# Overlapping consecutive edge-batch scatters, with a carry from the first tile of one batch into the last tile of the next

A Trainium2 kernel in raw Bass, reviewed for correctness before it was run.

## The reference

~~~python
import numpy as np
import jax
import jax.numpy as jnp
def _softmax(x, axis=-1):
    return jax.nn.softmax(x, axis=axis)
def _gelu(x):
    return jax.nn.gelu(x, approximate=True)
def _silu(x):
    return jax.nn.silu(x)
def _sigmoid(x):
    return jax.nn.sigmoid(x)
def _layernorm(x, axis=-1, eps=1e-05):
    m = jnp.mean(x, axis=axis, keepdims=True)
    v = jnp.var(x, axis=axis, keepdims=True)
    return (x - m) / jnp.sqrt(v + eps)
def _scatter_add(tgt, idx, src, axis=0):
    return tgt.at[idx].add(src)
def _segment_sum(src, seg, n):
    return jax.ops.segment_sum(src, seg, n)
kernel_name = 'mk_gnn_preln_d1_gnn_r64_02fad3'
def setup_inputs(seed: int=0):
    np.random.seed(seed)
    _w = jnp.asarray
    def _rec_inputs():
        import jax
        import jax.numpy as jnp
        _gk = jax.random.key(seed)
        x = -0.000929 + 1 * jax.random.normal(jax.random.fold_in(_gk, 1), (100000, 32), jnp.float32)
        src = jax.random.randint(jax.random.fold_in(_gk, 2), (25000,), 0, 100000, jnp.int32)
        dst = jax.random.randint(jax.random.fold_in(_gk, 3), (25000,), 0, 100000, jnp.int32)
        _o = jnp.argsort(dst, stable=True)
        src = src[_o]
        dst = dst[_o]
        edge_attr_4 = 0.00086875 + 0.999764 * jax.random.normal(jax.random.fold_in(_gk, 11), (25000, 4), jnp.float32)
        edge_attr_8 = jax.random.uniform(jax.random.fold_in(_gk, 12), (25000, 8), jnp.float32, 0.0, 1)
        return (x, src, dst, edge_attr_4, edge_attr_8)
    x, src, dst, edge_attr_4, edge_attr_8 = _rec_inputs()
    def _L0_gnn_setup():
        import jax, jax.numpy as jnp
        import numpy as np
        N = 512
        E = 8192
        MUL = 8
        NB = 8
        HR = 64
        NTP = 4 * MUL * MUL
        AVG_NEI = 16.0
        INV_SQRT3 = 1.0 / np.sqrt(3.0)
        ALPHA = 1.0 / np.sqrt(2.0 * MUL)
        key = jax.random.key(seed)
        ks = jax.random.split(key, 12)
        h = jax.random.normal(ks[0], (N, 4 * MUL), jnp.float32)
        edge_index = jax.random.randint(ks[1], (2, E), 0, N)
        edge_sh = jax.random.normal(ks[2], (E, 4), jnp.float32)
        edge_radial = jax.random.uniform(ks[3], (E, NB), jnp.float32)
        def lin(k, fi, fo):
            return (jax.random.normal(k, (fi, fo), jnp.float32) / np.sqrt(fi)).astype(jnp.float32)
        W1 = lin(ks[4], NB, HR)
        b1 = jnp.zeros((HR,), jnp.float32)
        W2 = lin(ks[5], HR, HR)
        b2 = jnp.zeros((HR,), jnp.float32)
        W3 = lin(ks[6], HR, NTP)
        b3 = jnp.zeros((NTP,), jnp.float32)
        Ws = jax.random.normal(ks[7], (MUL, MUL), jnp.float32)
        Wv = jax.random.normal(ks[8], (MUL, MUL), jnp.float32)
        return dict(h=h, edge_index=edge_index, edge_sh=edge_sh, edge_radial=edge_radial, n_atoms=N, W1=W1, b1=b1, W2=W2, b2=b2, W3=W3, b3=b3, Ws=Ws, Wv=Wv)
    _L0_gnn_all = _L0_gnn_setup()
    _L0_gnn_in = {k: v for k, v in _L0_gnn_all.items() if k in ('W1', 'b1', 'W2', 'b2', 'W3', 'b3', 'Ws', 'Wv')}
    del _L0_gnn_all
    return {'x': x, 'src': src, 'dst': dst, 'edge_attr_4': edge_attr_4, 'edge_attr_8': edge_attr_8, 'L0_gnn_W1': _L0_gnn_in['W1'], 'L0_gnn_b1': _L0_gnn_in['b1'], 'L0_gnn_W2': _L0_gnn_in['W2'], 'L0_gnn_b2': _L0_gnn_in['b2'], 'L0_gnn_W3': _L0_gnn_in['W3'], 'L0_gnn_b3': _L0_gnn_in['b3'], 'L0_gnn_Ws': _L0_gnn_in['Ws'], 'L0_gnn_Wv': _L0_gnn_in['Wv']}
def reference(x, src, dst, edge_attr_4, edge_attr_8, L0_gnn_W1, L0_gnn_b1, L0_gnn_W2, L0_gnn_b2, L0_gnn_W3, L0_gnn_b3, L0_gnn_Ws, L0_gnn_Wv):
    import jax
    import jax.numpy as jnp
    def _L0_gnn_ref(h, edge_index, edge_sh, edge_radial, n_atoms, W1, b1, W2, b2, W3, b3, Ws, Wv):
        import jax, jax.numpy as jnp
        import numpy as np
        N = 512
        E = 8192
        MUL = 8
        NB = 8
        HR = 64
        NTP = 4 * MUL * MUL
        AVG_NEI = 16.0
        INV_SQRT3 = 1.0 / np.sqrt(3.0)
        ALPHA = 1.0 / np.sqrt(2.0 * MUL)
        src, dst = (edge_index[0], edge_index[1])
        x = jax.nn.silu(edge_radial @ W1 + b1)
        x = jax.nn.silu(x @ W2 + b2)
        tpw = x @ W3 + b3
        P = MUL * MUL
        W00 = tpw[:, 0 * P:1 * P].reshape(-1, MUL, MUL)
        W110 = tpw[:, 1 * P:2 * P].reshape(-1, MUL, MUL)
        W01 = tpw[:, 2 * P:3 * P].reshape(-1, MUL, MUL)
        W10 = tpw[:, 3 * P:4 * P].reshape(-1, MUL, MUL)
        hs = h[:, :MUL]
        hv = h[:, MUL:].reshape(-1, MUL, 3)
        hs_e = hs[src]
        hv_e = hv[src]
        sh0 = edge_sh[:, 0]
        sh1 = edge_sh[:, 1:4]
        m0 = ALPHA * (jnp.einsum('eu,euw->ew', hs_e * sh0[:, None], W00) + INV_SQRT3 * jnp.einsum('eui,ei,euw->ew', hv_e, sh1, W110))
        m1 = ALPHA * (jnp.einsum('eu,ei,euw->ewi', hs_e, sh1, W01) + jnp.einsum('eui,euw->ewi', hv_e * sh0[:, None, None], W10))
        messages = jnp.concatenate([m0, m1.reshape(-1, 3 * MUL)], axis=-1)
        agg = jax.ops.segment_sum(messages, dst, num_segments=n_atoms) / np.sqrt(AVG_NEI)
        self0 = hs @ Ws / np.sqrt(MUL)
        self1 = jnp.einsum('nui,uw->nwi', hv, Wv) / np.sqrt(MUL)
        h_self = jnp.concatenate([self0, self1.reshape(-1, 3 * MUL)], axis=-1)
        return h_self + agg
    edge_index = jnp.stack([src, dst])
    h = jnp.maximum(_layernorm(x, axis=-1), 0.0)
    x = x + _L0_gnn_ref(h, edge_index, edge_attr_4, edge_attr_8, 100000, L0_gnn_W1, L0_gnn_b1, L0_gnn_W2, L0_gnn_b2, L0_gnn_W3, L0_gnn_b3, L0_gnn_Ws, L0_gnn_Wv)
    return x
_drawn_inputs = setup_inputs
def setup_inputs(seed=0):
    import zlib
    import numpy as np
    out = dict(_drawn_inputs(seed))
    spreads = {'L0_gnn_b1': (0.0, 0.8), 'L0_gnn_b2': (0.0, 2.0), 'L0_gnn_b3': (0.0, 2.0)}
    factors = {'edge_attr_4': 3.787,
     'edge_attr_8': 8.0,
     'L0_gnn_W1': 4.731,
     'L0_gnn_W2': 4.337,
     'L0_gnn_W3': 3.972,
     'L0_gnn_Ws': 8.0,
     'L0_gnn_Wv': 6.018}
    for name, (base, spread) in spreads.items():
        noise = np.random.default_rng([zlib.crc32(name.encode()), seed]).standard_normal(out[name].shape)
        drawn = base * np.exp(spread * noise) if base else spread * noise
        out[name] = jnp.asarray(drawn.astype(out[name].dtype))
    for name, factor in factors.items():
        out[name] = (out[name] * factor).astype(out[name].dtype)
    return out
~~~

## The kernel before

This version passed the check below.

Parts that the change does not touch are left out, as marked.

~~~python
import numpy as np
import concourse.bass as bass
from concourse import mybir
from contextlib import ExitStack
def gnn_layer(nc, x, src, dst, edge_sh, edge_radial, W1, b1, W2, b2, W3, b3, Ws, Wv, out):
    f32, bf16, i32 = mybir.dt.float32, mybir.dt.bfloat16, mybir.dt.int32
    ALU = mybir.AluOpType
    ACT = mybir.ActivationFunctionType
    X = mybir.AxisListType.X
    ds = bass.ds
    P = 128
    N, D = x.shape
    E = src.shape[0]
    MUL = Ws.shape[0]
    NB, HR = W1.shape
    NTP = W3.shape[1]
    EPS = 1e-5
    SCALE = float(1.0 / np.sqrt(2.0 * MUL) / np.sqrt(16.0))
    INV_SQRT3 = float(1.0 / np.sqrt(3.0))
    SELF = float(1.0 / np.sqrt(MUL))
    R = 16
    FULL = N // (P * R)
    CH = [(c * P * R, P, R) for c in range(FULL)]
# ... lines 24 to 28 left out
    NCH = len(CH)
    XS = 8
    DBODY = 8
    DLOOP = FULL // DBODY
    T = E // P
    TAIL = E - T * P
    UT, BT = 8, 4
    NU = T // UT
    NQ = 2 * NU + 1
    assert T + 1 == NU * UT + BT and TAIL > 0
    EARLY = NU // 2
    assert EARLY * 4 == FULL
    GT, GM, GL = 10, 17, 5
    GF = EARLY * GT + GM
    assert GF + GL * (NU // 2 - 1) + BT == T + 1
    DR = D + 1
    BW = BT * P
    HL = (NU // 2 - 2) // 2
    NS = 4
# ... lines 48 to 53 left out
    with ctx:
        def sb(name, shape, dt=f32):
            return ctx.enter_context(nc.sbuf_tensor(name, shape, dt))
        def sem(name):
            return ctx.enter_context(nc.semaphore(name))
# ... lines 59 to 105 left out
        x1 = sb("x1", [P, 4 * P])
        x2 = sb("x2", [P, 2, 4 * P])
        coef = sb("coef", [P, 2, UT, 6 * MUL])
        dotp = sb("dotp", [P, UT * 3 * MUL])
        prod = sb("prod", [P, BT, 6 * 64])
        red = sb("red", [P, BT, 4, MUL])
        outer = sb("outer", [P, BT, 3 * MUL])
        msg = sb("msg", [P, 2, BT, DR])
        dcol = sb("dcol", [P, NS, BT])
        dsq = sb("dsq", [P, BT * BW])
        eq = sb("eq", [P, 2, BT * BW])
        lcnt = sb("lcnt", [P, NS, BT])
        dmt_all = sb("dmt_all", [P, T + 1])
        first = sb("first", [P, BT])
        idx_f = sb("idx_f", [P, BT])
        idx_i = sb("idx_i", [P, NS, BT], i32)
        sums = sb("sums", [P, NS, BT * DR])
        ps = ctx.enter_context(nc.psum_tensor("ps", [P, 8 * 512], f32))
        def bank(b, n=1):
            return ps[:, b * 512:(b + n) * 512]
        psXT = [bank(0), bank(1)]
        psXC = [bank(2), bank(3)]
        psY = [bank(4), bank(5)]
        psV = [bank(6)[:, 0:R], bank(6)[:, R:2 * R]]
        psTP = [bank(0, 2), bank(2, 2)]
        psMLP = bank(7)
        psER = bank(6)[:, 0:P]
        psDT = bank(4)
        psSUM = bank(5)[:, 0:BT * DR]
        names = """selfw_zero zeroed w_loaded selfw_loaded selfw_scaled selfw_placed pool_const dve_const b3_split b3_placed
            spare_stored landed dst_pad dst_loaded dst_cast sh_loaded
            xsum_done xc_done xT_ready xT_copied xc_ready rs_done v_ready y_ready std_done rstd_done y_used o_done
            gsum_done gc_done gsq_done gvar_done gstd_done grstd_done h_done
            erT_ready erT_copied l1_ready x1_done l2_ready x2_done
            dot_done coef_done tp_ready prod_done red_done outer_done msg_done
            dcol_done dT_ready sq_done eq_done first_done idxf_done idx_done
            sum_ready sums_done scattered erlast_loaded dve_zero b3_scaled""".split()
        s = {n: sem(n) for n in names}
        x_loaded = [sem(f"x_loaded{i}") for i in range(XS)]
        stored = [sem(f"stored{i}") for i in range(XS)]
        src_loaded, src_pad, srclast_loaded = sem("src_loaded"), sem("src_pad"), sem("srclast_loaded")
        gathered = [sem(f"gathered{i}") for i in range(3)]
        er_loaded = [sem(f"er_loaded{i}") for i in range(2)]
        def rows(ap, c, base):
            _, p, r = CH[min(base, NCH - 1)]
            r0 = c * (P * R) if base < FULL else CH[base][0]
            return ap[ds(r0, p * r), :].rearrange("(p r) d -> p (r d)", p=p), p, r * D
        def unit_first(n):
            return GF + (n - EARLY - 1) * GL
        def unit_slot(odd):
            return 1 if odd else 2
        def unit_count(half, odd):
            return half * GL + (EARLY // 2 * GT + GL if odd else GL)
        block = ctx.enter_context(nc.Block())
        @block.sync
        def _(sp):
# ... lines 162 to 207 left out
            load_er(1, 1)
            sp.dma_start(er[2][:, 0:lt * NB], er_main[:, NU * UT * NB:T * NB]).then_inc(s["erlast_loaded"], 16)
            sp.dma_start(er[2][0:TAIL, lt * NB:(lt + 1) * NB], edge_radial[T * P:E, :]).then_inc(s["erlast_loaded"], 16)
            sp.dma_start(sh_all[0:TAIL, T * 4:T * 4 + 4], edge_sh[T * P:E, :]).then_inc(s["sh_loaded"], 16)
            sp.wait_ge(src_pad, 1)
# ... lines 213 to 243 left out
        def _(pool):
            pool.memset(ident[:, :], 0.0).then_inc(s["pool_const"], 1)
            pool.wait_ge(s["pool_const"], 1)
            pool.affine_select(out=ident[:, :], in_=ident[:, :], compare_op=ALU.not_equal, fill=1.0, base=0,
                               pattern=[[-1, P]], channel_multiplier=1).then_inc(s["pool_const"], 1)
            def gather(t, i, slot):
                pool.indirect_dma_start(xg[slot][:, i * D:(i + 1) * D], None, x,
                                        bass.IndirectOffsetOnAxis(ap=src_all[:, t:t + 1], axis=0))\
                    .then_inc(gathered[slot], 16)
            pool.wait_ge(src_loaded, 16)
            for n in range(EARLY):
                if n >= 2:
                    pool.wait_ge(s["gc_done"], n - 1)
                for i in range(GT):
                    gather(n * GT + i, i, n % 2)
                if n == 1:
                    pool.iota(rank_w[:, :], pattern=[[1, 1]], base=(127 + 63) << 23, channel_multiplier=-(1 << 23))\
                        .then_inc(s["pool_const"], 1)
                    pool.iota(trash_i[:, :], pattern=[[P, BT]], base=N, channel_multiplier=1).then_inc(s["pool_const"], 1)
                    pool.iota(dst_i[:, T:T + 1], pattern=[[1, 1]], base=N + (BT - 1) * P, channel_multiplier=1)\
                        .then_inc(s["dst_pad"], 1)
            pool.wait_ge(s["gc_done"], EARLY - 1)
            for i in range(GM):
                gather(EARLY * GT + i, i, 0)
            for i in range(GL):
                gather(GF + i, i, 2)
            pool.wait_ge(s["gc_done"], EARLY)
            for i in range(GL):
                gather(GF + GL + i, i, 1)
            def scatter(q, k):
                pool.wait_ge(s["idx_done"], q + 1)
                if k != 0:
                    pool.wait_ge(s["scattered"], q * 16 * BT)
                pool.nop(nofuse=True).then_inc(s["landed"], 1)
                for a in range(BT):
                    pool.indirect_dma_start(out, bass.IndirectOffsetOnAxis(ap=idx_i[:, k % NS, a:a + 1], axis=0),
                                            sums[:, k % NS, a * DR:a * DR + D], None, compute_op=ALU.add)\
                        .then_inc(s["scattered"], 16)
            def edge_pass(v):
                n, slot = EARLY + 3 + v, unit_slot(v % 2)
                t0 = unit_first(n)
                tiles = max(0, min(GL, T + 1 - t0))
                if tiles > 0:
                    if t0 + tiles > T:
                        pool.wait_ge(srclast_loaded, 16)
                    pool.wait_ge(s["gc_done"], n - 1)
                for k in range(4):
                    for i in range(k * tiles // 4, (k + 1) * tiles // 4):
                        gather(t0 + i, i, slot)
                    scatter(4 * v + k, 4 * v + k)
            for k in range(XS):
                pool.wait_ge(stored[k], 16 * len(range(k, NCH, XS)))
            pool.wait_ge(s["spare_stored"], 16)
            for v in range(NU // 2):
                edge_pass(v)
            scatter(NQ - 1, NQ - 1)
            pool.wait_ge(s["scattered"], NQ * 16 * BT)
        @block.scalar
        def _(act):
            def copy_xT(c, base):
                _, p, r = CH[base]
                n = r // 4 * P if base >= FULL else R * D
                act.wait_ge(s["xT_ready"], c + 1)
                if base >= 4:
                    act.wait_ge(s["xc_ready"], c - 3)
                act.activation(xTs[:, base // 2 % 2, 0:n], psXT[0][:, 0:n], ACT.Copy).then_inc(s["xT_copied"], 2)
            def relu_square(c, base):
                _, p, r = CH[base]
                n = r // 4 * P if base >= FULL else R * D
                if base % 2 == 0:
                    act.wait_ge(s["xc_ready"], c + 1)
                    centred = psXC[base // 2 % 2]
                else:
                    act.wait_ge(s["xT_ready"], c + 1)
                    centred = psXT[1]
                if base >= 2:
                    act.wait_ge(s["y_ready"], c - 1)
                if p < P:
                    n = p
                act.activation(sqT[:, base % 2, 0:n], centred[:, 0:n], ACT.Square)
                act.activation(rT[:, base % 2, 0:n], centred[:, 0:n], ACT.Relu).then_inc(s["rs_done"], 1)
            def node_std(c, base):
                _, p, r = CH[base]
# ... lines 327 to 329 left out
                act.activation(nstd[0:p, base % 2, 0:r], psV[base % 2][0:p, 0:r], ACT.Sqrt,
                               bias=epscol[0:p, :]).then_inc(s["std_done"], 1)
            def feat_square(n, w):
                act.wait_ge(s["gc_done"], n + 1)
                act.activation(gsq[:, 0:w * D], gc[:, 0:w * D], ACT.Square).then_inc(s["gsq_done"], 1)
            def feat_std(n, w):
                act.wait_ge(s["gvar_done"], n + 1)
                act.activation(gstd[:, 0:w], gvar[:, 0:w], ACT.Sqrt, bias=epscol[:, :], scale=1.0 / D)\
                   .then_inc(s["gstd_done"], 1)
            act.wait_ge(s["dve_const"], 1)
            act.activation(table_warm[:, :], epscol[:, :], ACT.Sqrt)
            def mlp_in(u, k):
                act.wait_ge(s["erT_ready"], u + 1)
                if k > 0:
                    act.wait_ge(s["l1_ready"], u)
                act.activation(erT[:, :], psER if k > 0 else psMLP[:, 0:P], ACT.Copy).then_inc(s["erT_copied"], 1)
            def mlp_one(u, k, w=4 * P):
                act.wait_ge(s["l1_ready"], u + 1)
                if k > 0:
                    act.wait_ge(s["l2_ready"], u)
                act.activation(x1[:, 0:w], psMLP[:, 0:w], ACT.Silu, bias=b1col[:, :]).then_inc(s["x1_done"], 1)
            def mlp_two(u, k, w=4 * P):
                act.wait_ge(s["l2_ready"], u + 1)
                if k > 1:
                    act.wait_ge(s["tp_ready"], 2 * u - 2)
                act.activation(x2[:, k % 2, 0:w], psMLP[:, 0:w], ACT.Silu, bias=b2col[:, :]).then_inc(s["x2_done"], 1)
            def dst_col(q, k):
                if k >= NS:
                    act.wait_ge(s["sq_done"], q - NS + 1)
                act.activation(dcol[:, k % NS, :], dst_f[:, ds(q * BT, BT)], ACT.Copy).then_inc(s["dcol_done"], 1)
            def node_step(c, base, i):
                if base < NCH and base % 2 == 0:
                    copy_xT(c, base)
                if 1 <= base <= NCH:
                    relu_square(c - 1, base - 1)
                if 2 <= base <= NCH + 1:
                    node_std(c - 2, base - 2)
                if 4 <= base < FULL:
                    n = 2 * i + base % 8 // 4 - 1
                    if base % 4 == 1:
                        feat_square(n, GT)
# ... lines 371 to 393 left out
            for c in range(FULL, NCH + 2):
                node_step(c, c, DLOOP)
            def copy_sums(q, k):
                act.wait_ge(s["sum_ready"], q + 1)
                if k >= NS:
                    act.wait_ge(s["landed"], q - NS + 2)
                act.activation(sums[:, k % NS, :], psSUM, ACT.Copy).then_inc(s["sums_done"], 1)
            def dst_square(q, k):
                act.wait_ge(s["dT_ready"], q + 1)
                act.wait_ge(s["dcol_done"], q + 1)
                if k >= 1:
                    act.wait_ge(s["eq_done"], q)
                for b in range(BT):
                    m = act.activation(dsq[:, b * BW:b * BW + (BT - b) * P], psDT[:, b * P:BW], ACT.Square,
                                       bias=dcol[:, k % NS, b:b + 1], scale=-1.0)
                m.then_inc(s["sq_done"], 1)
            def dst_equal(q, k):
                act.wait_ge(s["sq_done"], q + 1)
                if k >= 2:
                    act.wait_ge(s["sum_ready"], q - 1)
                if k >= NS:
                    act.wait_ge(s["idx_done"], q - NS + 1)
                e = eq[:, k % 2, :]
                act.activation(e.rearrange("p (b n) -> p b n", b=BT)[:, :, 0:P],
                               dsq[:, :].rearrange("p (b n) -> p b n", b=BT)[:, :, 0:P], ACT.Relu,
                               bias=onecol[:, :], scale=-4.0)
                for b in range(BT - 1):
                    o = slice(b * BW + P, b * BW + (BT - b) * P)
                    m = act.activation(e[:, o], dsq[:, o], ACT.Relu, bias=onecol[:, :], scale=-4.0,
                                       accum_out=lcnt[:, k % NS, b:b + 1])
                m.then_inc(s["eq_done"], 1)
            feat_std(EARLY, GM)
            act.wait_ge(s["w_loaded"], 16 * (2 + 8 + UT))
            mlp_one(0, 0)
            mlp_in(1, 1)
            mlp_two(0, 0)
            dst_square(0, 0)
            mlp_one(1, 1)
            dst_equal(0, 0)
            mlp_two(1, 1)
            def edge_pass(v, first, last):
                n = EARLY + 1 + v
                for h in range(2):
                    u, k = 2 * v + h, (h if first else h + 4)
                    q, kq = 2 * u, 2 * k
                    end = last and h == 1
                    if not end:
                        mlp_in(u + 2, k + 2)
                    if not (first and h == 0):
                        copy_sums(q - 1, kq - 1)
                    dst_square(q + 1, kq + 1)
                    if h == 0 and not first:
                        feat_std(n - 1, GL)
                    if not end:
                        mlp_one(u + 2, k + 2, 2 * P if last else 4 * P)
                        dst_col(q + 3, kq + 3)
                    dst_equal(q + 1, kq + 1)
                    if h == 1:
                        feat_square(n, BT if last else GL)
                    copy_sums(q, kq)
                    dst_square(q + 2, kq + 2)
                    if not end:
                        mlp_two(u + 2, k + 2, 2 * P if last else 4 * P)
                        dst_col(q + 4, kq + 4)
                    dst_equal(q + 2, kq + 2)
# ... lines 459 to 466 left out
        def _(pe):
# ... lines 468 to 511 left out
            def er_turn(u, k, slot, loads):
                if slot < 2:
                    pe.wait_ge(er_loaded[slot], 16 * loads)
                else:
                    pe.wait_ge(s["erlast_loaded"], 32)
                if k > 0:
                    pe.wait_ge(s["erT_copied"], u)
# ... lines 519 to 548 left out
            def dst_rows(q, k):
                pe.wait_ge(s["dcol_done"], q + 1)
                if k >= 1:
                    pe.wait_ge(s["sq_done"], q)
                else:
                    pe.wait_ge(s["y_used"], NCH - 1)
                for b in range(BT):
                    m = pe.transpose(psDT[:, b * P:(b + 1) * P], dcol[:, k % NS, b:b + 1].to_broadcast([P, P]), ident[:, :])
                m.then_inc(s["dT_ready"], 1)
            def node_step(c, base):
                if base < NCH:
                    transposes(c, base)
                if 1 <= base <= NCH and base % 2 == 1:
                    centre(c - 1, base - 1)
                if 2 <= base <= NCH + 1:
# ... lines 564 to 578 left out
                    node_step(i * DBODY + k, k + DBODY)
            for c in range(FULL, NCH + 2):
                node_step(c, c)
            def sum_batch(q, k):
                pe.wait_ge(s["msg_done"], q + 1)
                pe.wait_ge(s["eq_done"], q + 1)
                if k >= 1:
                    pe.wait_ge(s["sums_done"], q)
                for a in range(BT):
                    for b in [a] + list(range(a)):
                        o, n = b * BW + (a - b) * P, (DR if b == a else D)
                        m = pe.matmul(psSUM[:, a * DR:a * DR + n], eq[:, k % 2, o:o + P], msg[:, k % 2, b, 0:n],
                                      start=(b == a), stop=(b == a - 1 or a == 0))
                m.then_inc(s["sum_ready"], 1)
            er_turn(1, 1, 1, 1)
            layer2(0, 0)
            dst_rows(0, 0)
            pe.wait_ge(s["b3_placed"], 32)
            layer3(0, 0, 0)
            layer1(1, 1)
            layer2(1, 1)
            def edge_pass(v, first, last):
                for h in range(2):
                    u, k = 2 * v + h, (h if first else h + 4)
                    q, kq = 2 * u, 2 * k
                    end = last and h == 1
                    layer3(q + 1, kq + 1, u)
                    dst_rows(q + 1, kq + 1)
                    if not end:
                        er_turn(u + 2, k + 2, 2 if last else h, v + 2)
                    if not (first and h == 0):
                        sum_batch(q - 1, kq - 1)
                    if not end:
                        layer1(u + 2, k + 2, 2 if last else 4)
                    layer3(q + 2, kq + 2, u + 1)
                    dst_rows(q + 2, kq + 2)
                    sum_batch(q, kq)
                    if not end:
                        layer2(u + 2, k + 2, 2 if last else 4)
            edge_pass(0, True, False)
            with pe.Fori(1, NU // 2 - 1) as v:
                edge_pass(v, False, False)
            edge_pass(NU // 2 - 1, False, True)
            sum_batch(NQ - 2, NQ - 2)
            sum_batch(NQ - 1, NQ - 1)
        @block.vector
        def _(dve):
            dve.memset(onecol[:, :], 1.0)
            dve.memset(epscol[:, :], EPS).then_inc(s["dve_const"], 1)
            dve.memset(wself32[:, :], 0.0)
# ... lines 629 to 638 left out
            dve.memset(center[:, :], 0.0)
            dve.memset(ones3[:, :], 0.0).then_inc(s["dve_zero"], 1)
            dve.wait_ge(s["dve_zero"], 1)
            dve.memset(ones3[0:3, :], 1.0)
            for g in range(4):
                dve.memset(ones_g[g * D:(g + 1) * D, g:g + 1], 1.0 / D)
                m = dve.memset(center[g * D:(g + 1) * D, g * D:(g + 1) * D], -1.0 / D)
            m.then_inc(s["dve_zero"], 1)
            dve.wait_ge(s["dve_zero"], 2)
            dve.wait_ge(s["pool_const"], 2)
            dve.tensor_tensor(center[:, :], center[:, :], ident[:, :], ALU.add).then_inc(s["dve_const"], 1)
            def scale_weights():
                dve.wait_ge(s["w_loaded"], 16 * (2 + 8 + UT))
                for w in (w3blk, b3f):
# ... lines 653 to 655 left out
                    m = dve.tensor_scalar(v[:, :, MUL * MUL:2 * MUL * MUL], v[:, :, MUL * MUL:2 * MUL * MUL],
                                          SCALE * INV_SQRT3, None, ALU.mult)
                    m.then_inc(s["b3_scaled"], 1)
                dve.wait_ge(s["b3_scaled"], 2)
                dve.tensor_copy(b3rows[0:1, :], b3f[:, :]).then_inc(s["b3_scaled"], 1)
                dve.wait_ge(s["b3_scaled"], 3)
                dve.tensor_tensor(b3f[:, :], b3f[:, :], b3rows[0:1, :], ALU.subtract).then_inc(s["b3_scaled"], 1)
                dve.wait_ge(s["b3_scaled"], 4)
                dve.tensor_copy(b3mid[:, :], b3f[:, :]).then_inc(s["b3_scaled"], 1)
                dve.wait_ge(s["b3_scaled"], 5)
                dve.tensor_tensor(b3r[:, :], b3f[:, :], b3mid[:, :], ALU.subtract).then_inc(s["b3_scaled"], 1)
                dve.wait_ge(s["b3_scaled"], 6)
                dve.tensor_copy(b3lo[:, :], b3r[:, :]).then_inc(s["b3_split"], 1)
            def row_sums(c, base):
                _, p, r = CH[base]
                dve.wait_ge(x_loaded[base % XS], loaded_count(c, base))
                dve.tensor_reduce(nsum[0:p, base // 2 % 2, 0:r], xin[0:p, base % XS, 0:r * D].rearrange("p (r d) -> p r d", d=D),
                                  X, ALU.add).then_inc(s["xsum_done"], 2)
            def centre_rows(c, base):
                _, p, r = CH[base]
# ... lines 676 to 679 left out
                dve.scalar_tensor_tensor(out=xc[0:p, k, 0:r * D].rearrange("p (r d) -> p r d", d=D),
                                         in0=nsum[0:p, k, 0:r].rearrange("p (r a) -> p r a", a=1).to_broadcast([p, r, D]),
                                         scalar=-1.0 / D, in1=xin[0:p, base % XS, 0:r * D].rearrange("p (r d) -> p r d", d=D),
                                         op0=ALU.mult, op1=ALU.add).then_inc(s["xc_done"], 2)
            def loaded_count(c, base):
                if isinstance(c, int):
# ... lines 686 to 691 left out
            def node_scale(c, base):
# ... lines 693 to 698 left out
                dve.tensor_tensor(o, psY[base % 2][0:p, 0:r * D].rearrange("p (r d) -> p r d", d=D),
                                  nrstd[0:p, base % 2, 0:r].rearrange("p (r a) -> p r a", a=1).to_broadcast([p, r, D]),
                                  ALU.mult).then_inc(s["y_used"], 1)
            def node_add(c, base):
                _, p, r = CH[base]
                dve.wait_ge(s["y_used"], c + 1)
                dve.tensor_tensor(oc[0:p, base % XS, 0:r * D], oc[0:p, base % XS, 0:r * D], xin[0:p, base % XS, 0:r * D],
                                  ALU.add).then_inc(s["o_done"], 1)
            loop = {}
            def store_count(c, base):
# ... lines 709 to 713 left out
            def feat_sum(n, slot, count, w):
                dve.wait_ge(gathered[slot], count)
                dve.tensor_reduce(gsum[:, 0:w], gathered_rows(slot, w), X, ALU.add).then_inc(s["gsum_done"], 1)
            def feat_centre(n, slot, w):
                dve.wait_ge(s["gsum_done"], n + 1)
# ... lines 719 to 731 left out
            def feat_scale(n, t0, w):
                dve.wait_ge(s["grstd_done"], n + 1)
                dve.scalar_tensor_tensor(out=h_all[:, ds(t0 * D, w * D)].rearrange("p (t d) -> p t d", d=D),
                                         in0=gc[:, 0:w * D].rearrange("p (t d) -> p t d", d=D), scalar=0.0,
                                         in1=grstd[:, 0:w].rearrange("p (t a) -> p t a", a=1).to_broadcast([P, w, D]),
                                         op0=ALU.max, op1=ALU.mult).then_inc(s["h_done"], 1)
            def node_step(c, base, i):
                n = 2 * i + base % 8 // 4 - 1
# ... lines 740 to 774 left out
            dve.wait_ge(s["selfw_loaded"], 64)
            dve.tensor_scalar(wself32[:, :], wself32[:, :], SELF, None, ALU.mult).then_inc(s["selfw_scaled"], 1)
            for k in range(DBODY):
                node_step(k, k, 0)
# ... lines 779 to 790 left out
            dve.tensor_tensor(dmt_all[:, :].rearrange("p (q t) -> p q t", t=BT),
                              dst_f[:, :].rearrange("p (q t) -> p q t", t=BT),
                              trash[:, :].rearrange("p (a t) -> p a t", a=1).to_broadcast([P, NQ, BT]), ALU.subtract)
            with dve.Fori(1, DLOOP) as i:
                loop["i"] = i
# ... lines 796 to 799 left out
            def coefs(u, k, w=UT):
# ... lines 801 to 806 left out
                dve.tensor_tensor(dp, hv.rearrange("p t (u i) -> p t u i", i=3),
                                  sh[:, :, 1:4].rearrange("p t (a i) -> p t a i", a=1).to_broadcast([P, w, MUL, 3]),
                                  ALU.mult)
                m = dve.tensor_tensor(c[:, :, 0:MUL], hs, sh[:, :, 0:1].to_broadcast([P, w, MUL]), ALU.mult)
                m.then_inc(s["dot_done"], 1)
                dve.tensor_tensor(c[:, :, 3 * MUL:6 * MUL].rearrange("p t (i u) -> p t i u", i=3),
                                  hv.rearrange("p t (u i) -> p t i u", i=3),
                                  sh[:, :, 0:1].rearrange("p t (a i) -> p t a i", a=1).to_broadcast([P, w, 3, MUL]),
                                  ALU.mult)
                dve.tensor_copy(c[:, :, 2 * MUL:3 * MUL], hs)
                dve.wait_ge(s["dot_done"], u + 1)
                dve.tensor_reduce(c[:, :, MUL:2 * MUL], dp, X, ALU.add).then_inc(s["coef_done"], 1)
            def index_rank(q, k):
                dve.wait_ge(s["sums_done"], q + 1)
                rank = sums[:, k % NS, :].rearrange("p (t d) -> p t d", d=DR)[:, :, D]
                dve.scalar_tensor_tensor(out=first[:, :], in0=rank, scalar=rank_max[:, :], in1=dmt_all[:, ds(q * BT, BT)],
                                         op0=ALU.is_lt, op1=ALU.mult).then_inc(s["first_done"], 1)
            def index_later(q, k):
                dve.wait_ge(s["eq_done"], q + 1)
                dve.wait_ge(s["first_done"], q + 1)
                dve.scalar_tensor_tensor(out=idx_f[:, :], in0=lcnt[:, k % NS, :], scalar=0.5, in1=first[:, :],
                                         op0=ALU.is_lt, op1=ALU.mult).then_inc(s["idxf_done"], 1)
            def index_out(q, k):
                dve.wait_ge(s["idxf_done"], q + 1)
                dve.tensor_tensor(idx_i[:, k % NS, :], idx_f[:, :], trash[:, :], ALU.add).then_inc(s["idx_done"], 1)
            def products(q, k, u):
                r = k % 2
                w = psTP[k % 2].rearrange("p (t n) -> p t n", n=NTP)
                c = coef[:, k // 2 % 2, r * BT:(r + 1) * BT, :]
                dve.wait_ge(s["tp_ready"], q + 1)
                dve.wait_ge(s["coef_done"], u + 1)
                dve.tensor_tensor(prod[:, :, 0:192].rearrange("p t (g w) -> p t g w", w=MUL),
                                  w[:, :, 0:192].rearrange("p t (g w) -> p t g w", w=MUL),
                                  c[:, :, 0:24].rearrange("p t (g a) -> p t g a", a=1).to_broadcast([P, BT, 24, MUL]), ALU.mult)
                for i in range(3):
                    m = dve.tensor_tensor(prod[:, :, 192 + 64 * i:256 + 64 * i].rearrange("p t (g w) -> p t g w", w=MUL),
                                          w[:, :, 192:256].rearrange("p t (g w) -> p t g w", w=MUL),
                                          c[:, :, 24 + 8 * i:32 + 8 * i].rearrange("p t (g a) -> p t g a", a=1)
                                          .to_broadcast([P, BT, MUL, MUL]), ALU.mult)
                m.then_inc(s["prod_done"], 1)
            def sum_vectors(q, k):
                dve.wait_ge(s["prod_done"], q + 1)
                dve.tensor_reduce(red[:, :, :, :], prod[:, :, 128:384].rearrange("p t (g u w) -> p t g w u", u=MUL, w=MUL),
                                  X, ALU.add).then_inc(s["red_done"], 1)
            def sum_scalars(q, k):
                if k >= 2:
                    dve.wait_ge(s["sum_ready"], q - 1)
                dve.tensor_reduce(msg[:, k % 2, :, 0:MUL], prod[:, :, 0:128].rearrange("p t (u w) -> p t w u", w=MUL),
                                  X, ALU.add)
            def outer_product(q, k):
                dve.wait_ge(s["red_done"], q + 1)
                sh1 = sh_all[:, ds(q * (BT * 4), BT * 4)].rearrange("p (t k) -> p t k", k=4)[:, :, 1:4]
                dve.tensor_tensor(outer[:, :, :].rearrange("p t (w i) -> p t w i", i=3),
                                  red[:, :, 0, :].rearrange("p t (w a) -> p t w a", a=1).to_broadcast([P, BT, MUL, 3]),
                                  sh1.rearrange("p t (a i) -> p t a i", a=1).to_broadcast([P, BT, MUL, 3]), ALU.mult)\
                   .then_inc(s["outer_done"], 1)
            def vectors(q, k):
                dve.wait_ge(s["outer_done"], q + 1)
                dve.tensor_tensor(msg[:, k % 2, :, MUL:D].rearrange("p t (w i) -> p t w i", i=3),
                                  outer[:, :, :].rearrange("p t (w i) -> p t w i", i=3),
                                  red[:, :, 1:4, :].rearrange("p t i w -> p t w i"), ALU.add).then_inc(s["msg_done"], 1)
            dve.wait_ge(s["sh_loaded"], 32)
            def edge_pass(v, half, odd, first, last):
                n = EARLY + 1 + v
                fw = BT if last else GL
                was = EARLY * GT if first else unit_first(n - 1)
                ww = GM if first else GL
                slot = unit_slot(odd)
                count = 16 * (unit_count(half, odd) - (GL - BT if last else 0))
                for h in range(2):
                    u, ku = 2 * v + h, (h if first else h + 4)
                    dve.wait_ge(s["h_done"], n - 1 + h)
                    coefs(u, ku)
                    if first and h == 1:
                        index_rank(0, 0)
                        index_later(0, 0)
                        index_out(0, 0)
                    for r in range(2):
                        q, k = 2 * u + r, 2 * ku + r
                        ready = not first or h * r == 1
                        products(q, k, u)
                        if h == 1 and r == 0:
                            feat_sum(n, slot, count, fw)
                        if ready:
                            index_rank(q - 2, k - 2)
                        sum_vectors(q, k)
                        if h == 1 and r == 0:
                            feat_centre(n, slot, fw)
                        if ready:
                            index_later(q - 2, k - 2)
                        if h == 0 and r == 0 and not first:
                            feat_var(n - 1, ww)
                        sum_scalars(q, k)
                        if ready:
                            index_out(q - 2, k - 2)
                        outer_product(q, k)
                        if h == 0 and r == 1:
                            feat_rstd(n - 1, ww)
                        vectors(q, k)
                        if h == 0 and r == 1:
                            feat_scale(n - 1, was, ww)
            edge_pass(0, 0, 0, True, False)
            with dve.Fori(0, HL) as i:
                edge_pass(2 * i + 1, i, 1, False, False)
                edge_pass(2 * i + 2, i + 1, 0, False, False)
            v = NU // 2 - 1
            edge_pass(v, v // 2, 1, False, True)
            feat_var(NU, BT)
            feat_rstd(NU, BT)
            feat_scale(NU, NU * UT, BT)
            q = NQ - 1
            dve.wait_ge(s["h_done"], NU + 1)
            coefs(NU, NU, BT)
            products(q, q, NU)
            index_rank(q - 2, q - 2)
            sum_vectors(q, q)
            index_later(q - 2, q - 2)
            sum_scalars(q, q)
            index_out(q - 2, q - 2)
            outer_product(q, q)
            vectors(q, q)
            index_rank(q - 1, q - 1)
            index_later(q - 1, q - 1)
            index_out(q - 1, q - 1)
            index_rank(q, q)
            index_later(q, q)
            index_out(q, q)
_INS = ["x", "src", "dst", "edge_attr_4", "edge_attr_8", "L0_gnn_W1", "L0_gnn_b1", "L0_gnn_W2", "L0_gnn_b2",
        "L0_gnn_W3", "L0_gnn_b3", "L0_gnn_Ws", "L0_gnn_Wv"]
def kernel(**inputs):
    import numpy as _np
    import concourse.bacc as _bacc
    from concourse import mybir as _mybir
    from concourse.bass_utils import run_bass_kernel_spmd as _run
    nc = _bacc.Bacc("TRN2", target_bir_lowering=False, num_devices=1)
    arrays, args = {}, []
    for name in _INS:
        a = _np.ascontiguousarray(inputs[name])
        arrays[f"in_{name}_dram"] = a
        args.append(nc.dram_tensor(f"in_{name}_dram", a.shape, _mybir.dt.from_np(a.dtype), kind="ExternalInput").ap())
    n, d = inputs["x"].shape
    spare = 4 * 128
    args.append(nc.dram_tensor("out_dram", (n + spare, d), _mybir.dt.float32, kind="ExternalOutput").ap())
# ... lines 950 to 953 left out
~~~

## The change

Each batch of four edge tiles used to wait for every scatter of the batch before it. The new version issues tile 3 of a batch while tile 0 of the previous batch may still be in flight, counting tile 0 on its own semaphore `scattered_last`. To keep those two accumulating DMAs on different rows, ScalarE compares the previous batch's tile 0 destinations with the new tile 3. Matching sums are added into tile 3 by one extra matmul, and the matched tile 0 rows are sent to the spare rows.

~~~diff
--- before.py
+++ after.py
@@ -114,8 +114,12 @@
         dcol = sb("dcol", [P, NS, BT])
         dsq = sb("dsq", [P, BT * BW])
         eq = sb("eq", [P, 2, BT * BW])
         lcnt = sb("lcnt", [P, NS, BT])
+        csq = sb("csq", [P, P])
+        ceq = sb("ceq", [P, 2, P])
+        ccnt = sb("ccnt", [P, NS, 1])
+        carry = sb("carry", [P, 2, D])
         dmt_all = sb("dmt_all", [P, T + 1])
         first = sb("first", [P, BT])
         idx_f = sb("idx_f", [P, BT])
         idx_i = sb("idx_i", [P, NS, BT], i32)
@@ -138,9 +142,9 @@
             gsum_done gc_done gsq_done gvar_done gstd_done grstd_done h_done
             erT_ready erT_copied l1_ready x1_done l2_ready x2_done
             dot_done coef_done tp_ready prod_done red_done outer_done msg_done
             dcol_done dT_ready sq_done eq_done first_done idxf_done idx_done
-            sum_ready sums_done scattered erlast_loaded dve_zero b3_scaled""".split()
+            sum_ready sums_done scattered scattered_last idxc_done carry_done erlast_loaded dve_zero b3_scaled""".split()
         s = {n: sem(n) for n in names}
         x_loaded = [sem(f"x_loaded{i}") for i in range(XS)]
         stored = [sem(f"stored{i}") for i in range(XS)]
         src_loaded, src_pad, srclast_loaded = sem("src_loaded"), sem("src_pad"), sem("srclast_loaded")
@@ -270,16 +274,22 @@
             pool.wait_ge(s["gc_done"], EARLY)
             for i in range(GL):
                 gather(GF + GL + i, i, 1)
             def scatter(q, k):
+                def tile(a, signal):
+                    pool.indirect_dma_start(out, bass.IndirectOffsetOnAxis(ap=idx_i[:, k % NS, a:a + 1], axis=0),
+                                            sums[:, k % NS, a * DR:a * DR + D], None, compute_op=ALU.add)\
+                        .then_inc(signal, 16)
                 pool.wait_ge(s["idx_done"], q + 1)
                 if k != 0:
-                    pool.wait_ge(s["scattered"], q * 16 * BT)
+                    pool.wait_ge(s["scattered"], q * 16 * (BT - 1))
+                tile(BT - 1, s["scattered"])
+                if k != 0:
+                    pool.wait_ge(s["scattered_last"], q * 16)
                 pool.nop(nofuse=True).then_inc(s["landed"], 1)
-                for a in range(BT):
-                    pool.indirect_dma_start(out, bass.IndirectOffsetOnAxis(ap=idx_i[:, k % NS, a:a + 1], axis=0),
-                                            sums[:, k % NS, a * DR:a * DR + D], None, compute_op=ALU.add)\
-                        .then_inc(s["scattered"], 16)
+                for a in range(BT - 2, 0, -1):
+                    tile(a, s["scattered"])
+                tile(0, s["scattered_last"])
             def edge_pass(v):
                 n, slot = EARLY + 3 + v, unit_slot(v % 2)
                 t0 = unit_first(n)
                 tiles = max(0, min(GL, T + 1 - t0))
@@ -296,9 +306,10 @@
             pool.wait_ge(s["spare_stored"], 16)
             for v in range(NU // 2):
                 edge_pass(v)
             scatter(NQ - 1, NQ - 1)
-            pool.wait_ge(s["scattered"], NQ * 16 * BT)
+            pool.wait_ge(s["scattered"], NQ * 16 * (BT - 1))
+            pool.wait_ge(s["scattered_last"], NQ * 16)
         @block.scalar
         def _(act):
             def copy_xT(c, base):
                 _, p, r = CH[base]
@@ -354,9 +365,9 @@
                     act.wait_ge(s["tp_ready"], 2 * u - 2)
                 act.activation(x2[:, k % 2, 0:w], psMLP[:, 0:w], ACT.Silu, bias=b2col[:, :]).then_inc(s["x2_done"], 1)
             def dst_col(q, k):
                 if k >= NS:
-                    act.wait_ge(s["sq_done"], q - NS + 1)
+                    act.wait_ge(s["sq_done"], q - NS + 2)
                 act.activation(dcol[:, k % NS, :], dst_f[:, ds(q * BT, BT)], ACT.Copy).then_inc(s["dcol_done"], 1)
             def node_step(c, base, i):
                 if base < NCH and base % 2 == 0:
                     copy_xT(c, base)
@@ -402,8 +413,10 @@
                 act.wait_ge(s["dT_ready"], q + 1)
                 act.wait_ge(s["dcol_done"], q + 1)
                 if k >= 1:
                     act.wait_ge(s["eq_done"], q)
+                if k >= 1:
+                    act.activation(csq[:, :], psDT[:, BW - P:BW], ACT.Square, bias=dcol[:, (k - 1) % NS, 0:1], scale=-1.0)
                 for b in range(BT):
                     m = act.activation(dsq[:, b * BW:b * BW + (BT - b) * P], psDT[:, b * P:BW], ACT.Square,
                                        bias=dcol[:, k % NS, b:b + 1], scale=-1.0)
                 m.then_inc(s["sq_done"], 1)
@@ -416,8 +429,11 @@
                 e = eq[:, k % 2, :]
                 act.activation(e.rearrange("p (b n) -> p b n", b=BT)[:, :, 0:P],
                                dsq[:, :].rearrange("p (b n) -> p b n", b=BT)[:, :, 0:P], ACT.Relu,
                                bias=onecol[:, :], scale=-4.0)
+                if k >= 1:
+                    act.activation(ceq[:, k % 2, :], csq[:, :], ACT.Relu, bias=onecol[:, :], scale=-4.0,
+                                   accum_out=ccnt[:, (k - 1) % NS, :])
                 for b in range(BT - 1):
                     o = slice(b * BW + P, b * BW + (BT - b) * P)
                     m = act.activation(e[:, o], dsq[:, o], ACT.Relu, bias=onecol[:, :], scale=-4.0,
                                        accum_out=lcnt[:, k % NS, b:b + 1])
@@ -587,9 +603,14 @@
                 for a in range(BT):
                     for b in [a] + list(range(a)):
                         o, n = b * BW + (a - b) * P, (DR if b == a else D)
                         m = pe.matmul(psSUM[:, a * DR:a * DR + n], eq[:, k % 2, o:o + P], msg[:, k % 2, b, 0:n],
-                                      start=(b == a), stop=(b == a - 1 or a == 0))
+                                      start=(b == a), stop=(b == a - 1 and (a < BT - 1 or k == 0) or a == 0))
+                if k >= 1:
+                    pe.wait_ge(s["carry_done"], q)
+                    a = BT - 1
+                    m = pe.matmul(psSUM[:, a * DR:a * DR + D], ceq[:, k % 2, :], carry[:, (k - 1) % 2, :],
+                                  start=False, stop=True)
                 m.then_inc(s["sum_ready"], 1)
             er_turn(1, 1, 1, 1)
             layer2(0, 0)
             dst_rows(0, 0)
@@ -825,10 +846,20 @@
                 dve.wait_ge(s["eq_done"], q + 1)
                 dve.wait_ge(s["first_done"], q + 1)
                 dve.scalar_tensor_tensor(out=idx_f[:, :], in0=lcnt[:, k % NS, :], scalar=0.5, in1=first[:, :],
                                          op0=ALU.is_lt, op1=ALU.mult).then_inc(s["idxf_done"], 1)
-            def index_out(q, k):
+            def index_carry(q, k):
                 dve.wait_ge(s["idxf_done"], q + 1)
+                dve.scalar_tensor_tensor(out=carry[:, k % 2, :], in0=idx_f[:, 0:1].to_broadcast([P, D]), scalar=-0.5,
+                                         in1=sums[:, k % NS, 0:D], op0=ALU.is_lt, op1=ALU.mult).then_inc(s["carry_done"], 1)
+                dve.wait_ge(s["eq_done"], q + 2)
+                dve.scalar_tensor_tensor(out=idx_f[:, 0:1], in0=ccnt[:, k % NS, :], scalar=0.5, in1=idx_f[:, 0:1],
+                                         op0=ALU.is_lt, op1=ALU.mult).then_inc(s["idxc_done"], 1)
+            def index_out(q, k, last=False):
+                if last:
+                    dve.wait_ge(s["idxf_done"], q + 1)
+                else:
+                    dve.wait_ge(s["idxc_done"], q + 1)
                 dve.tensor_tensor(idx_i[:, k % NS, :], idx_f[:, :], trash[:, :], ALU.add).then_inc(s["idx_done"], 1)
             def products(q, k, u):
                 r = k % 2
                 w = psTP[k % 2].rearrange("p (t n) -> p t n", n=NTP)
@@ -879,8 +910,9 @@
                     coefs(u, ku)
                     if first and h == 1:
                         index_rank(0, 0)
                         index_later(0, 0)
+                        index_carry(0, 0)
                         index_out(0, 0)
                     for r in range(2):
                         q, k = 2 * u + r, 2 * ku + r
                         ready = not first or h * r == 1
@@ -895,8 +927,10 @@
                         if ready:
                             index_later(q - 2, k - 2)
                         if h == 0 and r == 0 and not first:
                             feat_var(n - 1, ww)
+                        if ready:
+                            index_carry(q - 2, k - 2)
                         sum_scalars(q, k)
                         if ready:
                             index_out(q - 2, k - 2)
                         outer_product(q, k)
@@ -920,18 +954,20 @@
             products(q, q, NU)
             index_rank(q - 2, q - 2)
             sum_vectors(q, q)
             index_later(q - 2, q - 2)
+            index_carry(q - 2, q - 2)
             sum_scalars(q, q)
             index_out(q - 2, q - 2)
             outer_product(q, q)
             vectors(q, q)
             index_rank(q - 1, q - 1)
             index_later(q - 1, q - 1)
+            index_carry(q - 1, q - 1)
             index_out(q - 1, q - 1)
             index_rank(q, q)
             index_later(q, q)
-            index_out(q, q)
+            index_out(q, q, True)
 _INS = ["x", "src", "dst", "edge_attr_4", "edge_attr_8", "L0_gnn_W1", "L0_gnn_b1", "L0_gnn_W2", "L0_gnn_b2",
         "L0_gnn_W3", "L0_gnn_b3", "L0_gnn_Ws", "L0_gnn_Wv"]
 def kernel(**inputs):
     import numpy as _np
~~~

## The check

The check is the build for the chip, then a run in the instruction-level simulator with its race detector on. The run must end, and the outputs must be finite and agree with the reference within bounds. The ways it can end:

A. it passes
B. a data race: two accesses to the same memory (SBUF, PSUM or DRAM) that nothing orders, a PSUM bank conflict among them
C. a semaphore race: a wait that different increments can meet, or an increment or clear that is not ordered with a wait and can change what the wait sees
D. deadlock or hang: instructions wait on each other for ever, whether the build finds the cycle, the simulator stops, or the run times out
E. NaN or inf turns up in an output or on the way
F. wrong values: finite, but they differ from the reference by more than the check allows
G. a read of memory that was never written or still holds another tile's data, or an access out of bounds
H. the build refuses the kernel: no space, an operand or instruction that the hardware rules do not allow, or a check of the builder such as low-precision accumulation
I. the chip stops the program with an error

## The review, before the run

With E = 25000: T = 195, TAIL = 40, NU = 24, NQ = 49.

**DRAM rows in flight together.** `tile(BT - 1, s["scattered"])` of batch q waits for `q * 16 * (BT - 1)` = 48q, which is every tile 1–3 DMA issued so far. Only tile 0 of q-1 can remain. Its index is `(ccnt < 0.5) * idx_f + trash`, so a row equal to any tile 3 destination becomes spare row N + p. Tile 3's spare rows are N + 384 + p, so the two are disjoint. Tiles 2, 1 and 0 follow `wait_ge(s["scattered_last"], q * 16)`. The old kernel already had four unordered scatters in flight on disjoint rows.

**Counts.** Each batch adds 48 to `scattered` and 16 to `scattered_last`. Every wait equals the total issued, so no partial set of increments can meet it. The final waits are 49·48 and 49·16.

**Carry values.** `carry` keeps tile 0's sum only where `idx_f < -0.5`, meaning first in its tile and with no later match in its batch. Duplicates inside a tile therefore carry once. `ceq[p, j]` as stationary operand gives row j the sum over p, which is the right orientation. Pad destinations never equal a real row.

**PSUM group.** Tile 3's group opens with `start=(b == a)`, and no later start clears bank 5 before the carry matmul. Its 32 columns accumulate and the rank column is untouched. `stop` moves to the carry matmul for k ≥ 1.

**Deadlock.** `sum_batch(q)` needs `carry_done` ≥ q, which is `index_carry(q-1)` in vector step q+1. That step needs `layer3(q+1)` and `copy_sums(q-1)`; PE issues `layer3(q+1)` and `sum_batch(q-1)` earlier. `index_carry(q)` waits for `eq_done` ≥ q+2. ScalarE issues `dst_equal(q+1)` before `copy_sums(q)`, which `index_rank(q)` already awaited. First pass: carry 0 at h = 1, carry 1 at q = 3. Tail: carries 46 and 47 precede sums 47 and 48. That makes 48 carries, and the last `index_out` uses `idxf_done`.

**Buffer reuse.**
- `carry[k % 2]`: its last reader `sum_batch(q-1)` precedes `copy_sums(q)`, which `index_rank(q)` awaited.
- `ceq[k % 2]`: `dst_equal` waits for `sum_ready` ≥ q-1, covering batch q-2.
- `ccnt`: the slot was last read by `index_carry(q-5)`, covered by `idx_done` ≥ q-3. Slots agree, for example 46 % 4 = 10 % 4 = 2.
- `csq`: written after `eq_done` ≥ q, read after `sq_done` ≥ q+1.
- `dcol`: batch q-NS+1 also reads the old slot now, and the wait was raised to `q - NS + 2`.
- `psDT`: the new read precedes the `sq_done` increment that releases the next `dst_rows`.
- `sums` and `idx_i`: `landed` still follows both scatter waits, so `copy_sums(q)` sees batch q-4 complete.

**Space, shapes, initialisation.** The new tiles take under 2 KiB per partition. Operands are fp32, the `accum_out` slice is [P, 1], and every new slot is written before it is read.

**Least trusted place.** In `index_carry`, the first instruction reads `idx_f[:, 0:1]` and the second overwrites it. The only wait between them is `dve.wait_ge(s["eq_done"], q + 2)`, which says nothing about the first instruction. This is a write after a read on one in-order engine. VectorE streams in order, and the Trainium skill's page on VectorE perf modes reports stale data for same-engine read-after-write, not this direction. The true read-after-writes here wait on `idxf_done` and `idxc_done`. A strict detector that wants a semaphore for same-engine write-after-read would report it. The old `dst_square` does wait on its own engine's `eq_done` before rewriting `dsq`, so this doubt is not fully closed.

Values, counts and wait cycles all close; what remains is how the detector treats that pair.

A 0.60, B 0.28, C 0.02, D 0.03, E 0.01, F 0.03, G 0.01, H 0.01, I 0.01

Forecast: A

## The result

The version failed with a data race.

~~~text
RaceCondition: Single-core race (core 0)
WRITE(idx_f) without proper synchronization with prior op READ(idx_f) which is DVE instruction #346, but this WRITE is only synchronized with DVE instructions through #345.
Prior Instruction I-3632 : DVE TensorScalarPtr wait:S[idxf_done]>=1 out=[dt.float32@carry_set:[[64, 128], [1, 32]]] in=[dt.float32@idx_f_set:[[4, 128], [0, 32]], -0.5, dt.float32@sums_set:[[528, 128], [1, 32]]] op0=AluOpType.is_lt reverse0=False op1=AluOpType.mult reverse1=False apply_transpose=False is_tensor_scalar_addr=False is_scalar_tensor_tensor=True is_tensor_tensor_scan=False negate_second_output=False  update:S[carry_done]++1
Current Instruction I-3634 : DVE TensorScalarPtr wait:S[eq_done]>=2 out=[dt.float32@idx_f_set:[[4, 128], [1, 1]]] in=[dt.float32@ccnt_set:[[4, 128], [1, 1]], 0.5, dt.float32@idx_f_set:[[4, 128], [1, 1]]] op0=AluOpType.is_lt reverse0=False op1=AluOpType.mult reverse1=False apply_transpose=False is_tensor_scalar_addr=False is_scalar_tensor_tensor=True is_tensor_tensor_scan=False negate_second_output=False  update:S[idxc_done]++1
~~~

## The repair

A later version passed the same check. Against the failing version:

~~~diff
--- before.py
+++ after.py
@@ -846,18 +846,19 @@
                 dve.wait_ge(s["eq_done"], q + 1)
                 dve.wait_ge(s["first_done"], q + 1)
                 dve.scalar_tensor_tensor(out=idx_f[:, :], in0=lcnt[:, k % NS, :], scalar=0.5, in1=first[:, :],
                                          op0=ALU.is_lt, op1=ALU.mult).then_inc(s["idxf_done"], 1)
             def index_carry(q, k):
                 dve.wait_ge(s["idxf_done"], q + 1)
                 dve.scalar_tensor_tensor(out=carry[:, k % 2, :], in0=idx_f[:, 0:1].to_broadcast([P, D]), scalar=-0.5,
                                          in1=sums[:, k % NS, 0:D], op0=ALU.is_lt, op1=ALU.mult).then_inc(s["carry_done"], 1)
                 dve.wait_ge(s["eq_done"], q + 2)
+                dve.wait_ge(s["carry_done"], q + 1)
                 dve.scalar_tensor_tensor(out=idx_f[:, 0:1], in0=ccnt[:, k % NS, :], scalar=0.5, in1=idx_f[:, 0:1],
                                          op0=ALU.is_lt, op1=ALU.mult).then_inc(s["idxc_done"], 1)
             def index_out(q, k, last=False):
                 if last:
                     dve.wait_ge(s["idxf_done"], q + 1)
                 else:
                     dve.wait_ge(s["idxc_done"], q + 1)
                 dve.tensor_tensor(idx_i[:, k % NS, :], idx_f[:, :], trash[:, :], ALU.add).then_inc(s["idx_done"], 1)
             def products(q, k, u):
~~~

## Why

The fault is in `index_carry`. Its first instruction reads the column being decided, `in0=idx_f[:, 0:1].to_broadcast([P, D])`, and writes `carry`. Its second overwrites that same column, `out=idx_f[:, 0:1]`, after only `dve.wait_ge(s["eq_done"], q + 2)`.

The message places the report in the first call, `index_carry(0, 0)`. The prior instruction carries `wait:S[idxf_done]>=1`, which is q + 1 with q = 0. The current one carries `wait:S[eq_done]>=2`, which is q + 2. That call stands in `edge_pass(0, 0, 0, True, False)` at `h == 1`.

The order of events is as follows.
- `index_later(0, 0)` writes `idx_f` and increments `idxf_done`.
- The wait `idxf_done >= 1` orders what follows behind that write. The report says the later write is ordered only through instruction #345. By the code, #345 is most likely this `index_later`, though the message does not name it.
- Instruction #346 reads `idx_f` 32 times per partition, through the step-0 pattern `[0, 32]`, and increments `carry_done`.
- The second instruction waits for `eq_done >= 2` and then writes `idx_f[:, 0:1]`.

`eq_done` is raised by ScalarE at the end of `dst_equal`. `dst_equal(1, 1)` waits for `sq_done` only, since neither k >= 2 nor k >= NS holds. Nothing on that path waits for `carry_done`, so the wait says nothing about #346. It orders the read of `ccnt` and leaves the write of `idx_f` after the read of `idx_f` uncovered. The detector does not take program order on VectorE as order between these two instructions.

Later calls do not close the gap either. `dst_equal` for batch q + 1 waits for `sum_ready` >= q, so through batch q - 1, and that sum waits at most for the carry of batch q - 2.

The older code met the same rule. `index_later` for the next batch overwrites `idx_f` after waiting on `first_done`. That increment comes from an `index_rank` issued behind the previous `index_out`, so the wait covers the old reader.

The repair is the one added line, `dve.wait_ge(s["carry_done"], q + 1)`. `carry_done` is incremented only by the reading instruction, once per batch, so the value q + 1 means this very read has completed. The write is then ordered behind it in every call. This supplies the missing order rather than hiding the pair from the detector. It cannot add a deadlock: the increment belongs to an earlier instruction in the same VectorE queue, which does not depend on the later wait.

The repair has no other line. The split of `scattered` and `scattered_last`, the `carry` matmul, `ceq`, `csq`, `ccnt` and the raised `dcol` wait are unchanged, and the repaired version passed the check with them.

The tool message names one race. Since the one-line repair passed, the check had no further objection on its run. The evidence does not settle whether the unrepaired order ever gives a wrong value in the simulator, because no output values of the failing run are shown.

## On a chip

Nothing shown settles whether a chip would go wrong: the VectorE page measures stale data without a semaphore for same-engine read-after-write, and reports no write-after-read case. If the write did overtake the broadcast read, the code says what would be lost: a row with `ccnt` above 0.5 has its `idx_f` set to 0, which fails `is_lt` against -0.5, so part of its `carry` becomes 0 while its tile 0 rows go to the spare rows.

## The review in hindsight

The review found the exact pair and the exact wait that does not cover it, put B at 0.28, and still chose A. The step that went wrong is resting the forecast on "VectorE streams in order, and the Trainium skill's page on VectorE perf modes reports stale data for same-engine read-after-write, not this direction." A page that reports one direction does not say that the race detector accepts the other unordered.

The code pointed to the answer. The review itself noted that `dst_square` waits on its own engine's `eq_done` before rewriting `dsq`. It also closed `csq` with "written after `eq_done` ≥ q", which is the same write-after-read on one engine. Asking the same of `idx_f`, namely which wait covers the read that increments `carry_done`, finds none, since `eq_done` comes from ScalarE and its value q + 2 does not depend on that read.

The check contradicted nothing else in the review: the repair touched no count, value or other buffer, and passed.

## What to carry to other kernels

When a change reads a buffer in one instruction and overwrites it in the next on the same engine, look for a wait on the reader's completion, or on the completion of a later compute instruction of that engine, or an explicit drain (an increment on a nop with no such wait or drain before it is not a completion signal). The detector here counted a write-after-read on one in-order engine as a race. A wait between the two on another engine's semaphore does not help unless that semaphore's path depends on the reader. Waits that the older code places before its own same-engine rewrites are a hint at which rule applies.
